# A change to a kernel

A Trainium2 kernel in raw Bass. Each change is traced through the code before it is run; then its result is given, and at the end why.

## The inputs

From the reference program:

~~~python
kernel_name = 'mk_early_fusion_d1_tok_img256_r4_139581'
~~~

The reference program's inputs, by name, type and shape:

~~~text
x: float32 [64, 64, 75, 3]
txt: float32 [64, 32, 64]
L0_tok_A: float32 [75, 75]
L0_tok_W0: float32 [3, 128]
L0_tok_b0: float32 [128]
L0_tok_g0: float32 [128]
L0_tok_be0: float32 [128]
L0_tok_m0: float32 [128]
L0_tok_v0: float32 [128]
L0_tok_W1: float32 [128, 128]
L0_tok_b1: float32 [128]
L0_tok_g1: float32 [128]
L0_tok_be1: float32 [128]
L0_tok_m1: float32 [128]
L0_tok_v1: float32 [128]
L0_tok_W2: float32 [128, 64]
L0_tok_b2: float32 [64]
L0_tok_g2: float32 [64]
L0_tok_be2: float32 [64]
L0_tok_m2: float32 [64]
L0_tok_v2: float32 [64]
L0_attn_Wq: float32 [64, 64]
L0_attn_bq: float32 [64]
L0_attn_Wk: float32 [64, 64]
L0_attn_bk: float32 [64]
L0_attn_Wv: float32 [64, 64]
L0_attn_bv: float32 [64]
L0_ffn_ln_w: float32 [64]
L0_ffn_ln_b: float32 [64]
L0_ffn_W: float32 [64, 64]
L0_ffn_b: float32 [64]
~~~

## The kernel

This version passes the check below. Parts that the changes do not touch are left out, as marked.

~~~python
from contextlib import ExitStack
import numpy as np
import concourse.bass as bass
from concourse import mybir
F32 = mybir.dt.float32
F16 = mybir.dt.float16
BF16 = mybir.dt.bfloat16
I32 = mybir.dt.int32
ALU = mybir.AluOpType
ACT = mybir.ActivationFunctionType
AX_X = mybir.AxisListType.X
RMAX = bass.bass_isa.ReduceOp.max
P = 128
B, T, V, CIN = 64, 64, 75, 3
FRAMES = B * T
C = 128
D = 64
TXT = 32
S = T + TXT
EPS = 1e-5
QUART = 4
GF = 5
GV = GF * V
PAIRS = QUART // 2
# ... lines 25 to 27 left out
HC = CHUNKS // 2 * C
GROUPS = 205
QF = GROUPS * GF
# ... lines 31 to 35 left out
FCH = 6
FR = B * S // P // FCH
# ... lines 38 to 42 left out
BANDW = sum(w for f, w in SPAN)
# ... lines 44 to 53 left out
def build(nc, x_v, txt, AT, A, W0T, W1, W2, par01, par1, par2, weights, out):
    zs = nc.dram_tensor("z_rows", [GROUPS, 2, 2, CIN, PAIRS * HC], F16, kind="Internal").ap()
    h2_dram = nc.dram_tensor("h2_rows", [B * S, D], F32, kind="Internal").ap()
    ctx = ExitStack()
    def sb(name, shape, dt=F32):
        return ctx.enter_context(nc.sbuf_tensor(name, shape, dt))
    def sem(name):
        return ctx.enter_context(nc.semaphore(name))
    with ctx:
        ps = ctx.enter_context(nc.psum_tensor("ps", [P, 8, 512], F32))
        AThi = sb("AThi", [P, BANDW], F16)
        ATlo = sb("ATlo", [P, BANDW], F16)
        abar = sb("abar", [P, GF, V])
        W0K = sb("W0K", [P, C], F16)
        W1hi = sb("W1hi", [P, C], F16)
        W1lo = sb("W1lo", [P, C], F16)
        W1s = sb("W1s", [P, C])
        negb1 = sb("negb1", [P, 1])
        W2s = sb("W2s", [P, D])
        b2row = sb("b2row", [P, D])
# ... lines 74 to 86 stand in the diff
    for half in range(2):
        eng.dma_start(zst[HALF * half:HALF * half + 4 * CIN, par],
# ... lines 89 to 95 stand in the diff
        def sem(name):
            return ctx.enter_context(nc.semaphore(name))
        XW = QUART * GF * CIN * ZF
        ZP = CIN * ZF
# ... lines 100 to 121 left out
        bpart = sb("bpart", [P, 3], F16)
        ones = sb("ones", [P, P])
# ... lines 124 to 136 left out
        chain = sem("vector_chain")
        id_made = sem("ident_made")
        var_ready = sem("var_ready")
        root_ready = sem("root_ready")
# ... lines 141 to 168 left out
        with nc.Block() as block:
# ... lines 170 to 179 left out
            def _(sp):
                for k in range(ZK):
                    if k == 2:
                        sp.wait_ge(loaded, NPAR * 16)
                    sp.dma_start(xs[:, k, :], x_v[:, k]).then_inc(x_loaded[k], 16)
                band_half(sp, 0)
                sp.wait_ge(zst_clear, 1)
                for k in range(ZK):
                    store_z(sp, z_stored[k][0], k, (0, 1), False)
                    if k < 2:
                        for stored in z_stored[0]:
                            sp.wait_ge(stored, ZSTORES * 16)
                        fetch(sp, zs, zst, zst_loaded, k, k)
            @block.scalar
            def _(act):
# ... lines 195 to 199 left out
                act.dma_start(row1[:].rearrange("p i c -> p (i c)"),
                              par1.rearrange("i c -> (i c)").partition_broadcast(P)).then_inc(loaded, 16)
                act.dma_start(row2[:].rearrange("p i c -> p (i c)"),
                              par2.rearrange("i c -> (i c)").partition_broadcast(P)).then_inc(loaded, 16)
                act.dma_start(w2[:], W2).then_inc(loaded, 16)
                def z_whole(n):
                    act.wait_ge(z_ready, n + 1)
                    k, q = divmod(n, QUART)
                    nc.scalar.activation(zf[0:ZP, k, :, q // 2, :, q % 2, :],
                                         ps[0:ZP, n % BANKS, 0:GP].rearrange("p (h t e) -> p h t e", h=2, e=HALF),
                                         ACT.Identity).then_inc(zf_done, 1)
                def roots():
                    act.wait_ge(var_ready, 3)
                    nc.scalar.activation(rc[:, 1, :], rc[:, 0, :], ACT.Sqrt).then_inc(root_ready, 1)
                    nc.scalar.activation(r1[:, 1, :], r1[:, 0, :], ACT.Sqrt).then_inc(root_ready, 1)
                    nc.scalar.activation(r2[:, 1, :], r2[:, 0, :], ACT.Sqrt).then_inc(root_ready, 1)
                def z_high(k):
                    act.wait_ge(zf_done, (k + 1) * QUART)
                    nc.scalar.activation(high(k), whole(k), ACT.Identity,
                                         scale=sz[0:ZP, :]).then_inc(zhi_done, 1)
# ... lines 220 to 227 left out
                for half in range(2):
                    act.wait_ge(band_loaded[half], len(pieces) * 16)
                nc.scalar.activation(AThi[:], band[:], ACT.Identity, scale=sc[:, 4:5]).then_inc(hi_made, 1)
                z_high(1)
                nc.scalar.activation(W1hi[:], w1[:], ACT.Identity, scale=sc[:, 7:8]).then_inc(hi_made, 1)
# ... lines 233 to 237 left out
            @block.gpsimd
            def _(pool):
                pool.memset(band[:], 0.0).then_inc(band_clear, 1)
                pool.memset(ident[:], 0.0).then_inc(id_made, 1)
                pool.wait_ge(id_made, 1)
                pool.affine_select(out=ident[:], in_=ident[:], compare_op=ALU.not_equal, fill=1.0, base=0,
                                   pattern=[[-1, P]], channel_multiplier=1).then_inc(id_made, 1)
                band_half(pool, 1)
# ... lines 246 to 251 stand in the diff
                    store_z(pool, z_stored[k][1], k, (2,), True)
            @block.vector
            def _(dve):
                done = [0]
                def link(ins):
                    done[0] += 1
                    ins.then_inc(chain, 1)
                    dve.wait_ge(chain, done[0])
                def together(steps):
                    for ins in steps:
                        ins.then_inc(chain, 1)
                    done[0] += len(steps)
                    dve.wait_ge(chain, done[0])
# ... lines 265 to 276 left out
                v_.tensor_scalar(rc[:, 0, :], cols[:, :, 4], EPS, None, ALU.add).then_inc(var_ready, 1)
                v_.tensor_scalar(r1[:, 0, :], row1[:, 4, :], EPS, None, ALU.add).then_inc(var_ready, 1)
                v_.tensor_scalar(r2[:, 0, :], row2[:, 4, :], EPS, None, ALU.add).then_inc(var_ready, 1)
                x_max(1)
                dve.wait_ge(root_ready, 3)
# ... lines 282 to 347 left out
                for i, src in enumerate((part[:, 0, :], part[:, 0, :], part[:, 1, :], part[:, 1, :], bpart[:])):
                    v_.tensor_copy(stack[:].rearrange("p (h r) -> p h r", h=2)[:, :, 3 * i:3 * i + 3],
                                   src.rearrange("p (one r) -> p one r", one=1).to_broadcast([P, 2, 3])).then_inc(stack_ready, 1)
# ... lines 351 to 364 left out
            def _(pe):
# ... lines 366 to 379 left out
                for n in range(ZN):
                    mix_input(n)
                    if n == 3:
                        pe.wait_ge(pool_filled, 1)
                        pe.wait_ge(abar_ready, 1)
                        nc.tensor.matmul(ps[:, BANKS, 0:1], ones[0:V, :], acol[:, 1:2], start=True, stop=True)
                        pe.wait_ge(loaded, NPAR * 16)
                        nc.tensor.matmul(ps[:, BANKS, 2 * C:2 * C + V], ones[0:V, :], a_rows[:], start=True, stop=True).then_inc(asum_ready, 1)
                    if n == 11:
                        pe.wait_ge(cvec_ready, 1)
                        nc.tensor.matmul(ps[:, BANKS, D:2 * D], cvec[:], w2[:], start=True, stop=True).then_inc(const_ready, 1)
                    if n == 15:
# ... lines 392 to 398 stand in the diff
        def sem(name):
            return ctx.enter_context(nc.semaphore(name))
        y0hi = sb("y0hi", [P, 2, PAIRS, 2 * HC], F16)
# ... lines 402 to 424 left out
        def steps(eng, body):
            for it in range(3):
                body(it, it % 2, (it - 1) // 2)
            with eng.Fori(1, LAST // 2 - 1) as k:
                body(k * 2 + 1, 1, k)
                body(k * 2 + 2, 0, k)
            body(LAST - 1, 1, LAST // 2 - 1)
            body(LAST, 0, LAST // 2 - 1, last=True)
# ... lines 433 to 438 left out
        with nc.Block() as block:
            @block.sync
            def _(sp):
                for pair in z_stored[1:]:
                    for stored_k in pair:
                        sp.wait_ge(stored_k, ZSTORES * 16)
                def body(it, par, pair, last=False):
                    if not isinstance(it, int) or it + 2 <= LAST:
# ... lines 447 to 452 stand in the diff
                    n = y0_unit(it, p)
                    if late(n, 1):
                        pe.wait_ge(y0f_done, n)
                        pe.wait_ge(y0lo_by_dve, n)
                    pe.wait_ge(zst_loaded[par], loads * (2 * 16))
                    for t in range(CHUNKS // 2):
                        for half in range(2):
                            rows = slice(HALF * half, HALF * half + HALF)
                            c0 = p * HC + t * C
                            last = nc.tensor.matmul(ps[:, Y0B + half, t * C:(t + 1) * C], zst[rows, par, c0:c0 + C],
                                                    W0K[rows, :], start=True, stop=True, skip_group_check=True)
# ... lines 464 to 481 left out
                def layer1(it, par, p):
# ... lines 483 to 489 left out
                    nc.tensor.matmul(o, W1lo[:], z1hi[:, par, p, :], start=False, stop=True).then_inc(y1_ready[0], 1)
# ... lines 491 to 493 left out
                    nc.tensor.matmul(ps[:, Y1B + 1, 0:GV], W1s[:], z1f[:, par, p, :], start=True, stop=True).then_inc(y1_ready[1], 1)
                layer0(0, 0, 1, 1)
                layer0(0, 0, 0, 1)
                def body(it, par, pair, last=False):
                    if not last:
                        layer0(it + 1, 1 - par, 1, pair + 2)
                    mix(it, par, 0)
                    mix(it, par, 1)
                    if not last:
                        layer0(it + 1, 1 - par, 0, pair + 2)
                    if late(it, 1):
                        layer1(it - 1, 1 - par, 1)
                    layer1(it, par, 0)
# ... lines 507 to 509 left out
            def _(act):
# ... lines 511 to 523 left out
                def body(it, par, pair, last=False):
                    if not last:
                        y0_high(it + 1, 1 - par, 1)
                    z1_high(it, par, 0)
                    if not last:
                        y0_high(it + 1, 1 - par, 0)
                    z1_high(it, par, 1)
                steps(act, body)
            @block.gpsimd
            def _(pool):
# ... lines 534 to 537 left out
                def halve(it, par, p):
# ... lines 539 to 542 left out
                    nc.gpsimd.tensor_tensor(y[:, :, U1:2 * U1], y[:, :, U1:2 * U1], y[:, :, 0:U1], ALU.add).then_inc(halved, 1)
                    pool.wait_ge(halved, n + 1)
                    nc.gpsimd.tensor_tensor(y[:, :, U2:V], y[:, :, U2:V], y[:, :, U1:U2], ALU.add).then_inc(quartered, 1)
                y0_low(0, 0, 1)
                y0_low(0, 0, 0)
                def body(it, par, pair, last=False):
                    if not last:
                        y0_low(it + 1, 1 - par, 1)
                    if late(it, 1):
                        halve(it - 1, 1 - par, 0)
                    if not last:
                        y0_low(it + 1, 1 - par, 0)
                    if late(it, 1):
                        halve(it - 1, 1 - par, 1)
# ... lines 557 to 560 left out
            def _(dve):
                def y0_low(it, par, p):
                    dve.wait_ge(y0hi_done, y0_unit(it, p) * 2 + 2)
                    nc.vector.scalar_tensor_tensor(y0lo[:, par, p, HC:2 * HC], ps[:, Y0B + 1, 0:HC], 0.0,
                                                   y0hi[:, par, p, HC:2 * HC], ALU.max, ALU.subtract).then_inc(y0lo_by_dve, 1)
                def z1_low(it, par, p):
                    dve.wait_ge(z1hi_done, pair_unit(it, p) + 1)
                    nc.vector.tensor_tensor(z1lo[:, par, p, :], ps[:, Z1B + 2 * p, 0:GV],
                                            z1hi[:, par, p, :], ALU.subtract).then_inc(z1lo_done, 1)
# ... lines 570 to 574 left out
                def pool_nodes(it, par):
                    dve.wait_ge(quartered, it * PAIRS + PAIRS)
                    nc.vector.tensor_reduce(pooledT[:, :, bass.ds(it * GF, GF)], y1[:, par, :, :, U2:V], AX_X,
                                            ALU.add).then_inc(pooled, 1)
                y0_low(0, 0, 1)
                y0_low(0, 0, 0)
                def body(it, par, pair, last=False):
                    if late(it, 1):
                        weigh(it - 1, 1 - par, 0, 1)
                    if late(it, 2):
                        pool_nodes(it - 2, par)
                    if not last:
                        y0_low(it + 1, 1 - par, 1)
                    z1_low(it, par, 0)
                    if late(it, 1):
                        weigh(it - 1, 1 - par, 1, 0)
                        weigh(it - 1, 1 - par, 1, 1)
                    if not last:
                        y0_low(it + 1, 1 - par, 0)
                    z1_low(it, par, 1)
                    weigh(it, par, 0, 0)
                steps(dve, body)
                weigh(LAST, 0, 0, 1)
                pool_nodes(LAST - 1, 1)
# ... lines 599 to 625 stand in the diff
                attend["sync"](sp)
# ... lines 627 to 773 stand in the diff
    v_ = nc.vector
    NG = 16
    GB = B // NG
    GP = GB // 2
    SCALE = float(D) ** -0.5
    def sb(name, shape, dt=F32):
        return ctx.enter_context(nc.sbuf_tensor(name, shape, dt))
    def sem(name):
        return ctx.enter_context(nc.semaphore(name))
# ... lines 783 to 787 left out
    val = sb("val", [S, B, D])
# ... lines 789 to 794 left out
    h2 = sb("h2", [S, B, D])
# ... lines 796 to 811 left out
    av_ready = sem("av_ready")
    av_done = sem("av_done")
    h2_done = sem("h2_done")
# ... lines 815 to 827 stand in the diff
        return bass.ds(g * n, n)
    def sync(sp):
        ready = 0
        for c in range(FCH):
            need = -(-(c + 1) * P * FR // (GB * S))
            with sp.Fori(ready, need) as g:
                sp.wait_ge(h2_done, g + 1)
                sp.dma_start(h2_dram.rearrange("(b s) d -> s b d", s=S)[:, grp(g)], h2[:, grp(g)]).then_inc(stored, 16)
            sp.wait_ge(stored, need * 16)
            if c >= 1:
# ... lines 838 to 844 stand in the diff
                if not isinstance(g, int) or g >= 1:
                    pool.wait_ge(hn_ready, g)
                nc.gpsimd.tensor_tensor(hc[:], h[:, grp(g), :], spread(mean[:, grp(g)], S, GB),
                                        ALU.subtract).then_inc(centred, 1)
                pool.wait_ge(centred, g + 1)
                if not isinstance(g, int) or g >= 1:
                    pool.wait_ge(hT_ready, g)
                nc.gpsimd.tensor_tensor(hn[:], hc[:], spread(rstd[:, grp(g)], S, GB), ALU.mult).then_inc(hn_ready, 1)
            if on(4):
                g = t - 4
# ... lines 855 to 862 stand in the diff
                pe.wait_ge(prT_done, g + 1)
                if not isinstance(g, int) or g >= 1:
                    pe.wait_ge(av_done, g)
                for i, j in enumerate(ORDER):
                    last = nc.tensor.matmul(ps[0:S, AV, j * D:(j + 1) * D], prT[:, i, :], val[:, bass.ds(g * GB + j, 1), :].rearrange("p one d -> p (one d)"),
                                            start=True, stop=True)
                last.then_inc(av_ready, 1)
            if on(2):
# ... lines 871 to 874 left out
                for j in ORDER:
                    half = slice(D * (j % 2), D * (j % 2) + D)
                    last = nc.tensor.matmul(ps[0:S, SC + j % 2, j // 2 * S:(j // 2 + 1) * S], qT[half, j // 2, :],
                                            kT[half, j // 2, :], start=True, stop=True)
# ... lines 879 to 900 left out
            if on(0):
                g = t
                pe.wait_ge(hn_ready, g + 1)
                if not isinstance(g, int) or g >= 1:
                    pe.wait_ge(hT_done, g)
                for i in range(GP):
# ... lines 907 to 913 stand in the diff
                g = t - 3
                act.wait_ge(prT_ready, g + 1)
                nc.scalar.activation(prT[:].rearrange("p b s -> p (b s)"), ps[0:S, PT, 0:GB * S],
                                     ACT.Identity).then_inc(prT_done, 1)
            if on(1):
                g = t - 1
                act.wait_ge(qk_ready, g + 1)
                for i, o in enumerate((qT, kT)):
                    nc.scalar.activation(o[:].rearrange("p g s -> p (g s)"), ps[:, QK, i * GP * S:(i + 1) * GP * S],
                                         ACT.Identity, bias=bqk[:, i:i + 1]).then_inc(qk_done, 1)
            if on(0):
                g = t
                act.wait_ge(hT_ready, g + 1)
                nc.scalar.activation(hT[:].rearrange("p g s -> p (g s)"), ps[:, HT, 0:GP * S],
                                     ACT.Identity).then_inc(hT_done, 1)
            if on(2):
                g = t - 2
                act.wait_ge(dif_done, g + 1)
                if not isinstance(g, int) or g >= 1:
                    act.wait_ge(den_done, g)
# ... lines 934 to 940 stand in the diff
                dve.wait_ge(av_ready, g + 1)
                dve.wait_ge(inv_done, g + 1)
                v_.tensor_tensor(h2[:, grp(g), :], ps[0:S, AV, 0:GB * D].rearrange("p (b d) -> p b d", d=D),
# ... lines 944 to 949 left out
            if on(3):
                g = t - 3
                dve.wait_ge(exp_done, g + 1)
                v_.tensor_reduce(den[:, grp(g)].rearrange("p (j i) -> p i j", i=2), pr[:].rearrange("p (i j) s -> p i j s", i=2),
                                 AX_X, ALU.add).then_inc(den_done, 1)
            if on(2):
# ... lines 956 to 959 left out
                v_.tensor_tensor(dif[:].rearrange("p (i j) s -> p i j s", i=2), scores,
                                 top[:].rearrange("p (i j one) -> p i j one", i=2, one=1).to_broadcast([S, 2, GP, S]),
                                 ALU.subtract).then_inc(dif_done, 1)
            if on(1):
                g = t - 1
                dve.wait_ge(val_ready, g + 1)
                v_.tensor_tensor(val[:, grp(g), :], ps[0:S, VB, 0:GB * D].rearrange("p (b d) -> p b d", d=D),
                                 bvrow[0:S].rearrange("p (one d) -> p one d", one=1).to_broadcast([S, GB, D]),
                                 ALU.add).then_inc(val_done, 1)
            if on(3):
# ... lines 970 to 978 stand in the diff
    TB = CH
    NG = 6
    N = ITERS * CH
    LAG = 5
    def sb(name, shape, dt=F32):
        return ctx.enter_context(nc.sbuf_tensor(name, shape, dt))
    def sem(name):
        return ctx.enter_context(nc.semaphore(name))
    x0 = sb("x0", [P, CH, W])
    th = sb("th", [P, 2, W])
    g_ = sb("g", [P, NG, CR, D])
    gn = sb("gn", [P, 2, CP, P])
    gT = sb("gT", [P, 2, CP * P])
# ... lines 992 to 1004 stand in the diff
    y0_made = sem("y0_made")
    y_ready = [sem("y_ready_by_tensor"), sem("y_ready_by_vector")]
    g_done = sem("g_done")
# ... lines 1008 to 1015 left out
    def steps(eng, body, before=None):
        for s in range(2 * CH):
            if before and s < CH:
                before(s)
            body(s, s % CH, lambda lag, s=s: s - lag >= 0, lambda lag, s=s: (s - lag) // 2 - CH // 2)
        with eng.Fori(1, ITERS - 1) as it:
            for c in range(CH):
                body(it * CH + CH + c, c, lambda lag: True, lambda lag, c=c: it * (CH // 2) + (c - lag) // 2)
        for s in range(N, N + LAG):
            body(s, s - N, lambda lag, s=s: 0 <= s - lag < N, lambda lag, s=s: (s - lag) // 2 - CH // 2)
# ... lines 1026 to 1031 left out
    def means(pairs, b):
        return pairs[:, b].rearrange("p j (i k) -> p (j i) k", i=2)[:, :, 1]
    def rows(c):
        return h2[:, c, :].rearrange("p (r d) -> p r d", d=D)
# ... lines 1036 to 1039 left out
    def sync(sp):
        for c in range(CH):
            sp.wait_ge(out_done, c + 1)
            sp.dma_start(out_rows[c], h2[:, c, :]).then_inc(stored, 16)
        sp.wait_ge(stored, CH * 16)
    def pool_root(pool, c):
        pool.wait_ge(var0_done, c + 1)
        nc.gpsimd.tensor_tensor(rs0[:, c, :], var0[:, c, :], expo[:], ALU.pow).then_inc(rs0_done, 1)
    def pool_centre(pool, c):
        pool.wait_ge(var0_done, c + 1)
# ... lines 1050 to 1058 stand in the diff
            pool_centre(pool, CENTRE_AT.index(t))
    def gpsimd(pool):
        def before(s):
            if s in LATE_STATS_AT:
                pool_root(pool, EARLY + LATE_STATS_AT.index(s))
        def body(s, c, on, half):
            if on(1):
                n, b = s - 1, (c - 1) % 2
                pool.wait_ge(var_done, n + 1)
                if late(n, 2):
                    pool.wait_ge(gn_done, n - 1)
                nc.gpsimd.tensor_tensor(rs[:, b, :], var[:, b, :], expo[:], ALU.pow).then_inc(rs_done, 1)
        steps(pool, body, before)
    def scalar(act):
        nc.scalar.activation(warm[:], ident[:, 0:1], ACT.Silu)
        def body(s, c, on, half):
            if on(0):
# ... lines 1076 to 1079 left out
                if late(s, CH + 2):
                    act.wait_ge(y_ready[c % 2], half(2) + 1)
# ... lines 1082 to 1085 left out
            if on(1):
# ... lines 1087 to 1089 left out
                else:
                    act.wait_ge(y_ready[cn % 2], half(1) + 1)
                if late(n, NG):
                    act.wait_ge(gn_done, n - NG + 1)
                nc.scalar.activation(g_[:, cn % NG].rearrange("p r d -> p (r d)"), x0[:, cn, :] if opening(n) else ps[:, cn, :],
                                     ACT.Silu).then_inc(g_done, 1)
            if on(4):
# ... lines 1097 to 1100 left out
                nc.scalar.activation(gT[:, b, :], ps[:, TB + b, :], ACT.Identity).then_inc(gT_done, 1)
        steps(act, body)
    def tensor(pe):
        def body(s, c, on, half):
            if on(5):
                n, cn, b = s - 5, (c - 5) % CH, (c - 5) % 2
                pe.wait_ge(gT_done, n + 1)
                nc.tensor.matmul(ps[:, cn, :], ones[:], brow[:], start=True, stop=False, skip_group_check=True)
                for j in range(CP):
                    last = nc.tensor.matmul(ps[:, cn, j * P:(j + 1) * P], gT[:, b, j * P:(j + 1) * P], wf,
                                            start=False, stop=(j == CP - 1), skip_group_check=True)
                last.then_inc(x_ready, 1)
            if on(0) and c % 2 == 0 and not opening(s):
                pe.wait_ge(th_done, s + 1)
                nc.tensor.matmul(ps[:, c, :], pct[:], th[:, c % 2, :], start=False, stop=True,
                                 skip_group_check=True).then_inc(y_ready[0], 1)
            if on(3):
                n, b = s - 3, (c - 3) % 2
                pe.wait_ge(gn_done, n + 1)
                if late(n, 2):
                    pe.wait_ge(gT_done, n - 1)
                for j in range(CP):
                    last = nc.tensor.transpose(ps[:, TB + b, j * P:(j + 1) * P], gn[:, b, j, :], ident[:])
                last.then_inc(gT_ready, 1)
        steps(pe, body)
# ... lines 1126 to 1145 left out
    def vector(dve):
        def before(s):
            if s in LATE_STATS_AT:
                c = EARLY + LATE_STATS_AT.index(s)
                first_statistics(dve, c)
                v_.tensor_tensor(x0[:, c, :].rearrange("p (r d) -> p r d", d=D), rows(c),
                                 spread(means(bs0, c), P, CR), ALU.subtract).then_inc(centred[1], 1)
            if s in LATE_SCALE_AT:
                c = EARLY + LATE_SCALE_AT.index(s)
                dve.wait_ge(centred[1], c - EARLY + 1)
                first_scale(dve, c)
        def body(s, c, on, half):
# ... lines 1158 to 1182 left out
    prepare = {"gpsimd": prepare_pool, "vector": prepare_vector}
    return prepare, {"sync": sync, "gpsimd": gpsimd, "tensor": tensor, "scalar": scalar, "vector": vector}
TOK = ["b", "g", "be", "m", "v"]
def kernel(**inputs):
# ... lines 1187 to 1189 left out
    frames = a["x"].reshape(FRAMES, V, CIN)[np.minimum(np.arange(QUART * QF), FRAMES - 1)]
# ... lines 1191 to 1217 left out
~~~

## The check

Each version is built for the chip and then run in the instruction-level simulator with its race detector on. The run must end, and the outputs must be finite and agree with the reference within bounds. A version can fail by a data race, a semaphore race, a deadlock, NaN or inf, wrong values, a read of memory that it has not written, or a refusal by the build. The simulator fills memory that was never written with NaN and refuses most reads of bytes that still belong to an earlier tile.

## Change 1, to the kernel above

~~~diff
--- before.py
+++ after.py
@@ -74,13 +74,31 @@
         ident = sb("ident", [P, P])
         zst = sb("z_static", [P, 2, PAIRS * HC], F16)
         pooledT = sb("pooledT", [P, QUART, QF])
+        w4 = sb("w4", [P, 4, P])
+        wcol = sb("wcol", [P, 4])
+        wrow = sb("wrow", [P, 2, D])
+        wfT = sb("wfT", [D, D])
+        h = sb("h", [S, B, D])
+        w_clear = sem("w_clear")
+        w_loaded = sem("w_loaded")
+        txt_loaded = sem("txt_loaded")
+        def load_last(eng):
+            W4, w_cols, w_rows = weights
+            eng.dma_start(h[T:S], txt.rearrange("b s d -> s b d")).then_inc(txt_loaded, 16)
+            eng.wait_ge(w_clear, 1)
+            for i in range(2):
+                half = slice(D * i, D * i + D)
+                eng.dma_start(w4[half, :, half], W4).then_inc(w_loaded, 16)
+                eng.dma_start(wcol[half, :], w_cols).then_inc(w_loaded, 16)
+            eng.dma_start(wfT[:], W4[:, 3, :]).then_inc(w_loaded, 16)
+            eng.dma_start(wrow[:].rearrange("p i d -> p (i d)"), w_rows.partition_broadcast(P)).then_inc(w_loaded, 16)
         z_stored = [(sem(f"z_stored_by_sync{k}"), sem(f"z_stored_by_pool{k}")) for k in range(ZK)]
         zst_loaded = [sem(f"z_static_loaded{i}") for i in range(2)]
         with nc.sbuf_tensor("zp", [P, ZK, 2, 2, PAIRS * HC], F16) as zp:
             setup(nc, ps, x_v, AT, A, W0T, W1, W2, par01, par1, par2, zs, zp, zst, z_stored, zst_loaded,
-                  AThi, ATlo, abar, W0K, W1hi, W1lo, W1s, negb1, W2s, b2row, ident)
-            tokenise(nc, ps, zs, zst, z_stored, zst_loaded, pooledT, AThi, ATlo, abar, W0K, W1hi, W1lo, W1s, negb1)
-        fuse(nc, ps, pooledT, h2_dram, txt, weights, W2s, b2row, ident, out)
+                  AThi, ATlo, abar, W0K, W1hi, W1lo, W1s, negb1, W2s, b2row, ident, w4, w_clear)
+            tokenise(nc, ps, zs, zst, z_stored, zst_loaded, pooledT, AThi, ATlo, abar, W0K, W1hi, W1lo, W1s, negb1, load_last)
+        fuse(nc, ps, pooledT, h2_dram, W2s, b2row, ident, w4, wcol, wrow, wfT, h, w_loaded, txt_loaded, out)
 ZSTORES = 2
 def fetch(eng, zs, zst, zst_loaded, it, par):
     src = zs[bass.ds(it, 1)].rearrange("one h w c e -> h (one w c) e")
@@ -89,7 +107,7 @@
                       src[half].rearrange("(one r) e -> one r e", one=1).to_broadcast([2, 2 * CIN, PAIRS * HC])
                       ).then_inc(zst_loaded[par], 16)
 def setup(nc, ps, x_v, AT, A, W0T, W1, W2, par01, par1, par2, zs, zp, zst, z_stored, zst_loaded,
-          AThi, ATlo, abar, W0K, W1hi, W1lo, W1s, negb1, W2s, b2row, ident):
+          AThi, ATlo, abar, W0K, W1hi, W1lo, W1s, negb1, W2s, b2row, ident, w4, w_clear):
     with ExitStack() as ctx:
         def sb(name, shape, dt=F32):
             return ctx.enter_context(nc.sbuf_tensor(name, shape, dt))
@@ -246,6 +264,7 @@
                 pool.memset(ones[:], 1.0).then_inc(pool_filled, 1)
                 pool.memset(stack[:], 0.0).then_inc(pool_filled, 1)
                 pool.memset(zst[:], 1.0).then_inc(zst_clear, 1)
+                pool.memset(w4[:], 0.0).then_inc(w_clear, 1)
                 pool.wait_ge(max_ready, 1)
                 pool.partition_all_reduce(mxa[:], mx[:], P, RMAX).then_inc(max_all, 1)
                 for k in range(ZK):
@@ -392,7 +411,7 @@
                         pe.wait_ge(stack_ready, 5)
                         pe.wait_ge(id_made, 2)
                         nc.tensor.transpose(ps[:, BANKS, C:2 * C], stack[:], ident[:]).then_inc(stack_t, 1)
-def tokenise(nc, ps, zs, zst, z_stored, zst_loaded, pooledT, AThi, ATlo, abar, W0K, W1hi, W1lo, W1s, negb1):
+def tokenise(nc, ps, zs, zst, z_stored, zst_loaded, pooledT, AThi, ATlo, abar, W0K, W1hi, W1lo, W1s, negb1, load_last):
     with ExitStack() as ctx:
         def sb(name, shape, dt=F32):
             return ctx.enter_context(nc.sbuf_tensor(name, shape, dt))
@@ -447,6 +466,7 @@
                         sp.wait_ge(y0_ready, it * PAIRS + PAIRS)
                         fetch(sp, zs, zst, zst_loaded, it + 2, par)
                 steps(sp, body)
+                load_last(sp)
             @block.tensor
             def _(pe):
                 def layer0(it, par, p, loads):
@@ -599,27 +619,25 @@
                 weigh(LAST, 0, 1, 0)
                 weigh(LAST, 0, 1, 1)
                 pool_nodes(LAST, 0)
-def fuse(nc, ps, pooledT, h2_dram, txt, weights, W2s, b2row, ident, out):
+def fuse(nc, ps, pooledT, h2_dram, W2s, b2row, ident, w4, wcol, wrow, wfT, h, w_loaded, txt_loaded, out):
     with ExitStack() as keep:
         def kept(name, shape, dt=F32):
             return keep.enter_context(nc.sbuf_tensor(name, shape, dt))
-        w4 = kept("w4", [P, 4, P])
         wq, wk, wv, wf = (w4[:, i, :] for i in range(4))
-        wcol = kept("wcol", [P, 4])
-        wrow = kept("wrow", [P, 2, D])
         bqk, bvrow = wcol[:, 0:2], wrow[:, 0, :]
         pct = kept("pct", [P, P])
         ones = kept("ones_b", [P, P], BF16)
         brow = kept("brow", [P, FW], BF16)
+        expo = kept("expo", [P, FR])
         h2r = kept("h2r", [P, FCH, FW])
         h2_loaded = keep.enter_context(nc.semaphore("h2_loaded"))
-        h = kept("h", [S, B, D])
-        mean = kept("mean", [S, B])
+        pairs = kept("bn_pairs_h", [S, B // 2, 6])
+        mean = pairs[:].rearrange("p j (i k) -> p (j i) k", i=2)[:, :, 1]
         rstd = kept("rstd", [S, B])
-        tokens(nc, ps, pooledT, txt, weights, W2s, b2row, ident, w4, wcol, wrow,
-               pct, ones, brow, h, mean, rstd)
         with nc.Block() as block:
-            prepare, last_pass = feed_forward(nc, keep, ps, h2r, h2_loaded, ident, wf, pct, ones, brow, out)
+            prepare, last_pass = feed_forward(nc, keep, ps, h2r, h2_loaded, ident, wf, pct, ones, brow, expo, out)
+            token = tokens(nc, keep, ps, pooledT, W2s, b2row, ident, w4, wcol, wrow, wfT, w_loaded, txt_loaded,
+                           pct, ones, brow, expo, h, pairs, rstd)
             attend = attention(nc, keep, ps, h2_dram, h2r, h2_loaded, ident, wq, wk, wv, bqk, bvrow, h, mean, rstd)
             @block.sync
             def _(sp):
@@ -627,147 +645,147 @@
                 last_pass["sync"](sp)
             @block.gpsimd
             def _(pool):
-                attend["gpsimd"](pool, prepare["gpsimd"])
+                token["gpsimd"](pool)
+                attend["gpsimd"](pool, token["gpsimd_step"], prepare["gpsimd"])
                 last_pass["gpsimd"](pool)
             @block.tensor
             def _(pe):
-                attend["tensor"](pe)
+                token["tensor"](pe)
+                attend["tensor"](pe, token["tensor_step"])
                 last_pass["tensor"](pe)
             @block.scalar
             def _(act):
+                token["scalar"](act)
                 attend["scalar"](act)
                 last_pass["scalar"](act)
             @block.vector
             def _(dve):
-                attend["vector"](dve, prepare["vector"])
+                token["vector"](dve)
+                attend["vector"](dve, token["vector_step"], prepare["vector"])
                 last_pass["vector"](dve)
-def tokens(nc, ps, pooledT, txt, weights, W2s, b2row, ident, w4, wcol, wrow,
-           pct, ones, brow, h, mean, rstd):
-    W4, w_cols, w_rows = weights
+def tokens(nc, ctx, ps, pooledT, W2s, b2row, ident, w4, wcol, wrow, wfT, w_loaded, txt_loaded,
+           pct, ones, brow, expo, h, pairs, rstd):
     wf, ln_w, ln_b, bf = w4[:, 3, :], wcol[:, 2:3], wcol[:, 3:4], wrow[:, 1, :]
     v_ = nc.vector
-    NT = FRAMES // P
-    TG = 4
     BG = 8
+    NT = B // BG
+    AHEAD = 3
+    MEANS = 4
+    NW = 6
     frames = pooledT[:].rearrange("p q f -> p (q f)")
-    with ExitStack() as ctx:
-        def sb(name, shape, dt=F32):
-            return ctx.enter_context(nc.sbuf_tensor(name, shape, dt))
-        def sem(name):
-            return ctx.enter_context(nc.semaphore(name))
-        halves = sb("halves", [P, P])
-        wfT = sb("wfT", [D, D])
-        lbx = sb("lbx", [D, P])
-        bres = sb("bres", [P, 2, D])
-        bpart = sb("bias_part", [P, D], BF16)
-        bs = sb("bn_parts_h", [S, B, 6])
-        st = sb("st", [S, 6, B])
-        w_clear = sem("w_clear")
-        w_loaded = sem("w_loaded")
-        txt_loaded = sem("txt_loaded")
-        chain = sem("vector_chain2")
-        tok_ready = sem("tok_ready")
-        tok_done = sem("tok_done")
-        wl_ready = sem("wl_ready")
-        mean_ready = sem("mean_ready")
-        var_ready = sem("var_ready2")
-        root_ready = sem("root_ready2")
-        with nc.Block() as block:
-            @block.sync
-            def _(sp):
-                sp.dma_start(h[T:S], txt.rearrange("b s d -> s b d")).then_inc(txt_loaded, 16)
-            @block.scalar
-            def _(act):
-                act.wait_ge(w_clear, 1)
-                for i in range(2):
-                    half = slice(D * i, D * i + D)
-                    act.dma_start(w4[half, :, half], W4).then_inc(w_loaded, 16)
-                    act.dma_start(wcol[half, :], w_cols).then_inc(w_loaded, 16)
-                act.dma_start(wfT[:], W4[:, 3, :]).then_inc(w_loaded, 16)
-                act.dma_start(wrow[:].rearrange("p i d -> p (i d)"), w_rows.partition_broadcast(P)).then_inc(w_loaded, 16)
-                act.wait_ge(var_ready, 1)
-                nc.scalar.activation(st[:, 2, :], st[:, 1, :], ACT.Sqrt).then_inc(root_ready, 1)
-            @block.vector
-            def _(dve):
-                done = [0]
-                def link(ins):
-                    done[0] += 1
-                    ins.then_inc(chain, 1)
-                    dve.wait_ge(chain, done[0])
-                v_.memset(w4[:], 0.0).then_inc(w_clear, 1)
-                link(v_.memset(halves[:], 0.0))
-                for i in range(2):
-                    link(v_.memset(halves[D * i:D * i + D, D * i:D * i + D], 1.0 / D))
-                v_.memset(ones[:], 1.0)
-                v_.tensor_scalar(pct[:], ident[:], 0.01, None, ALU.mult)
-                link(v_.memset(brow[:], 0.0))
-                dve.wait_ge(txt_loaded, 16)
-                def fold_weights():
-                    dve.wait_ge(w_loaded, 6 * 16)
-                    link(v_.tensor_scalar(wf, wf, ln_w, D ** 0.5, ALU.mult, ALU.mult))
-                    v_.tensor_copy(lbx[:], ln_b[0:D].to_broadcast([D, P])).then_inc(wl_ready, 1)
-                    dve.wait_ge(mean_ready, 1)
-                    link(v_.tensor_tensor(wf, wf, ps[:, 4, 0:P], ALU.subtract))
-                    dve.wait_ge(mean_ready, 2)
-                    link(v_.tensor_tensor(bres[:, 0, :], bf, ps[:, 5, 0:D], ALU.add))
-                    for i in range(3):
-                        r = slice(32 * i, 32 * i + 1)
-                        v_.tensor_copy(brow[r, :].rearrange("p (r d) -> p r d", d=D),
-                                       bres[r, i % 2, :].rearrange("p (one d) -> p one d", one=1).to_broadcast([1, FR, D]))
-                        if i < 2:
-                            link(v_.tensor_copy(bpart[:], bres[:, i % 2, :]))
-                            link(v_.tensor_tensor(bres[:, 1 - i % 2, :], bres[:, i % 2, :], bpart[:], ALU.subtract))
-                def finish(g):
-                    dve.wait_ge(tok_ready, g + 1)
-                    v_.tensor_tensor(h[0:T, g * BG:(g + 1) * BG, :],
-                                     ps[0:T, 2 + g % 2, :].rearrange("p (b d) -> p b d", b=BG),
-                                     b2row[0:T].rearrange("p (one d) -> p one d", one=1).to_broadcast([T, BG, D]),
-                                     ALU.add).then_inc(tok_done, 1)
-                    dve.wait_ge(tok_done, g + 1)
-                    for b in range(g * BG, (g + 1) * BG):
-                        last = v_.bn_stats(bs[:, b, :], h[:, b, :])
-                    return last
-                for g in range(NT // TG):
-                    if g == 2:
-                        fold_weights()
-                    if g >= 2:
-                        finish(g - 2)
-                finish(NT // TG - 2)
-                link(finish(NT // TG - 1))
-                v_.tensor_tensor(st[:, 0, :], bs[:, :, 1], bs[:, :, 4], ALU.add).then_inc(chain, 1)
-                v_.tensor_tensor(st[:, 5, :], bs[:, :, 2], bs[:, :, 5], ALU.add).then_inc(chain, 1)
-                done[0] += 2
-                link(v_.tensor_tensor(st[:, 3, :], bs[:, :, 1], bs[:, :, 4], ALU.subtract))
-                v_.tensor_scalar(mean[:], st[:, 0, :], 0.5, None, ALU.mult)
-                link(v_.scalar_tensor_tensor(st[:, 4, :], st[:, 3, :], D / 4.0, st[:, 3, :], ALU.mult, ALU.mult))
-                link(v_.tensor_tensor(st[:, 5, :], st[:, 5, :], st[:, 4, :], ALU.add))
-                v_.tensor_scalar(st[:, 1, :], st[:, 5, :], 1.0 / D, EPS, ALU.mult, ALU.add).then_inc(var_ready, 1)
-                dve.wait_ge(root_ready, 1)
-                inverse_root(link, v_, st[:, 2, :], st[:, 1, :], rstd[:], st[:, 4, :])
-            @block.tensor
-            def _(pe):
-                def means():
-                    pe.wait_ge(wl_ready, 1)
-                    nc.tensor.matmul(ps[:, 4, 0:P], halves[:], wf, start=True, stop=True).then_inc(mean_ready, 1)
-                    nc.tensor.matmul(ps[:, 5, 0:D], lbx[:], wfT[:], start=True, stop=True).then_inc(mean_ready, 1)
-                def make_tokens(g):
-                    if g >= 2:
-                        pe.wait_ge(tok_done, g - 1)
-                    for j in range(BG):
-                        b = g * BG + j
-                        last = nc.tensor.matmul(ps[0:T, 2 + g % 2, j * D:(j + 1) * D], frames[:, b * T:(b + 1) * T],
-                                                W2s[:], start=True, stop=True)
-                    last.then_inc(tok_ready, 1)
-                for g in range(NT // TG):
-                    make_tokens(g)
-                    if g == 1:
-                        means()
-def inverse_root(link, v_, root, x, out, tmp):
-    link(v_.reciprocal(out, root))
-    link(v_.tensor_tensor(tmp, out, out, ALU.mult))
-    link(v_.tensor_tensor(tmp, tmp, x, ALU.mult))
-    link(v_.tensor_scalar(tmp, tmp, -0.5, 1.5, ALU.mult, ALU.add))
-    link(v_.tensor_tensor(out, out, tmp, ALU.mult))
+    square = pairs[:].rearrange("p j (i k) -> p (j i) k", i=2)[:, :, 2]
+    def sb(name, shape, dt=F32):
+        return ctx.enter_context(nc.sbuf_tensor(name, shape, dt))
+    def sem(name):
+        return ctx.enter_context(nc.semaphore(name))
+    halves = sb("halves", [P, P])
+    lbx = sb("lbx", [D, P])
+    bres = sb("bres", [P, 2, D])
+    bpart = sb("bias_part", [P, D], BF16)
+    var = sb("var64_h", [S, B])
+    chain = sem("vector_chain2")
+    halves_clear = sem("halves_clear")
+    filled = sem("constants_filled")
+    pct_made = sem("pct_made")
+    tok_ready = sem("tok_ready")
+    tok_done = sem("tok_done")
+    bn_made = sem("bn_made_h")
+    var_ready = sem("var_ready2")
+    rstd_ready = sem("rstd_ready")
+    wl_ready = sem("wl_ready")
+    mean_ready = sem("mean_ready")
+    w_eight = sem("w_times_eight")
+    folded = sem("folded")
+    def bank(g):
+        return 7 - g if g < AHEAD else 7
+    def batches(g):
+        return slice(g * BG, (g + 1) * BG)
+    def make_tokens(pe, g):
+        if g >= AHEAD:
+            pe.wait_ge(tok_done, g if g > AHEAD else 1)
+        for j in range(BG):
+            b = g * BG + j
+            last = nc.tensor.matmul(ps[0:T, bank(g), j * D:(j + 1) * D], frames[:, b * T:(b + 1) * T],
+                                    W2s[:], start=True, stop=True)
+        last.then_inc(tok_ready, 1)
+    def tensor(pe):
+        for g in range(AHEAD):
+            make_tokens(pe, g)
+        pe.wait_ge(wl_ready, 1)
+        pe.wait_ge(filled, 2)
+        nc.tensor.matmul(ps[:, MEANS, 0:P], halves[:], wf, start=True, stop=True).then_inc(mean_ready, 1)
+        nc.tensor.matmul(ps[:, MEANS, P:P + D], lbx[:], wfT[:], start=True, stop=True).then_inc(mean_ready, 1)
+        pe.wait_ge(w_eight, 1)
+    def tensor_step(pe, t):
+        if t == 2:
+            pe.wait_ge(folded, 1)
+            pe.wait_ge(pct_made, 1)
+        if t == 3:
+            pe.wait_ge(tok_done, AHEAD)
+        if t % 2 == 0 and 2 <= t and t // 2 + 2 < NT:
+            make_tokens(pe, t // 2 + 2)
+    def scalar(act):
+        nc.scalar.activation(pct[:], ident[:], ACT.Identity, scale=0.01).then_inc(pct_made, 1)
+        act.wait_ge(w_loaded, NW * 16)
+        nc.scalar.activation(w4[:, 0:3, :], w4[:, 0:3, :], ACT.Identity, scale=D ** 0.5).then_inc(w_eight, 1)
+    def gpsimd(pool):
+        pool.memset(expo[:], -0.5)
+        pool.memset(ones[:], 1.0)
+        pool.memset(brow[:], 0.0)
+        pool.memset(halves[:], 0.0).then_inc(halves_clear, 1)
+        pool.wait_ge(halves_clear, 1)
+        for i in range(2):
+            pool.memset(halves[D * i:D * i + D, D * i:D * i + D], 1.0 / D).then_inc(filled, 1)
+        pool.wait_ge(filled, 2)
+    def gpsimd_step(pool, t):
+        if t % 2 == 0 and t // 2 < NT:
+            g = t // 2
+            pool.wait_ge(var_ready, g + 1)
+            nc.gpsimd.tensor_tensor(rstd[:, batches(g)], var[:, batches(g)], expo[0:S, 0:BG], ALU.pow).then_inc(rstd_ready, 1)
+            pool.wait_ge(rstd_ready, g + 1)
+    def finish(dve, g):
+        dve.wait_ge(tok_ready, g + 1)
+        v_.tensor_tensor(h[0:T, batches(g), :], ps[0:T, bank(g), :].rearrange("p (b d) -> p b d", b=BG),
+                         b2row[0:T].rearrange("p (one d) -> p one d", one=1).to_broadcast([T, BG, D]),
+                         ALU.add).then_inc(tok_done, 1)
+        dve.wait_ge(tok_done, g + 1)
+        for j in range(g * BG // 2, (g + 1) * BG // 2):
+            last = v_.bn_stats(pairs[:, j, :], h[:, 2 * j:2 * j + 2, :].rearrange("p i d -> p d i"))
+        last.then_inc(bn_made, 1)
+        dve.wait_ge(bn_made, g + 1)
+        v_.tensor_scalar(var[:, batches(g)], square[:, batches(g)], D * EPS, None, ALU.add).then_inc(var_ready, 1)
+    def vector(dve):
+        done = [0]
+        def link(ins):
+            done[0] += 1
+            ins.then_inc(chain, 1)
+            dve.wait_ge(chain, done[0])
+        def fold_weights():
+            dve.wait_ge(w_loaded, NW * 16)
+            link(v_.tensor_scalar(wf, wf, ln_w, D ** 0.5, ALU.mult, ALU.mult))
+            v_.tensor_copy(lbx[:], ln_b[0:D].to_broadcast([D, P])).then_inc(wl_ready, 1)
+            dve.wait_ge(mean_ready, 1)
+            link(v_.tensor_tensor(wf, wf, ps[:, MEANS, 0:P], ALU.subtract))
+            dve.wait_ge(mean_ready, 2)
+            link(v_.tensor_tensor(bres[:, 0, :], bf, ps[:, MEANS, P:P + D], ALU.add))
+            dve.wait_ge(filled, 2)
+            for i in range(3):
+                r = slice(32 * i, 32 * i + 1)
+                last = v_.tensor_copy(brow[r, :].rearrange("p (r d) -> p r d", d=D),
+                                      bres[r, i % 2, :].rearrange("p (one d) -> p one d", one=1).to_broadcast([1, FR, D]))
+                if i < 2:
+                    link(v_.tensor_copy(bpart[:], bres[:, i % 2, :]))
+                    link(v_.tensor_tensor(bres[:, 1 - i % 2, :], bres[:, i % 2, :], bpart[:], ALU.subtract))
+            last.then_inc(folded, 1)
+        dve.wait_ge(txt_loaded, 16)
+        for g in range(2):
+            finish(dve, g)
+        fold_weights()
+    def vector_step(dve, t):
+        if t % 2 == 1 and (t + 3) // 2 < NT:
+            finish(dve, (t + 3) // 2)
+    return {"tensor": tensor, "tensor_step": tensor_step, "scalar": scalar, "gpsimd": gpsimd, "gpsimd_step": gpsimd_step,
+            "vector": vector, "vector_step": vector_step}
 def spread(ap, rows, n):
     return ap.rearrange("p (n one) -> p n one", one=1).to_broadcast([rows, n, D])
 def attention(nc, ctx, ps, h2_dram, h2r, h2_loaded, ident, wq, wk, wv, bqk, bvrow, h, mean, rstd):
@@ -815,13 +833,11 @@
     stored = sem("h2_stored")
     HT, QK, VB, SC, PT, AV = 0, 1, 2, 3, 5, 6
     ORDER = [j for i in range(2) for j in range(i, GB, 2)]
-    def steps(eng, body, after=None):
-        for t in range(4):
-            body(t, lambda lag, t=t: t - lag >= 0)
-        with eng.Fori(4, 10) as t:
-            body(t, lambda lag: True)
-        for t in range(10, NG + 4):
-            body(t, lambda lag, t=t: t - lag < NG)
+    def steps(eng, body, before=None, after=None):
+        for t in range(NG + 4):
+            if before:
+                before(eng, t)
+            body(t, lambda lag, t=t: 0 <= t - lag < NG)
             if after:
                 after(eng, t)
     def grp(g, n=GB):
@@ -838,7 +854,7 @@
                 sp.wait_ge(h2_loaded, c * 16)
             sp.dma_start(h2r[:, c, :], h2_dram.rearrange("(c p n) d -> c p (n d)", c=FCH, p=P)[c]).then_inc(h2_loaded, 16)
             ready = need
-    def gpsimd(pool, prepare):
+    def gpsimd(pool, token, prepare):
         def body(t, on):
             if on(0):
                 g = t
@@ -855,8 +871,8 @@
                 pool.wait_ge(av_done, g + 1)
                 nc.gpsimd.tensor_tensor(h2[:, grp(g), :], h2[:, grp(g), :], h[:, grp(g), :],
                                         ALU.add).then_inc(h2_done, 1)
-        steps(pool, body, prepare)
-    def tensor(pe):
+        steps(pool, body, token, prepare)
+    def tensor(pe, token):
         def body(t, on):
             if on(4):
                 g = t - 4
@@ -907,7 +923,7 @@
                     last = nc.tensor.transpose(ps[:, HT, i * S:(i + 1) * S],
                                                hn[:, 2 * i:2 * i + 2, :].rearrange("p b d -> p (b d)"), ident[0:S, 0:S])
                 last.then_inc(hT_ready, 1)
-        steps(pe, body)
+        steps(pe, body, token)
     def scalar(act):
         def body(t, on):
             if on(3):
@@ -934,7 +950,7 @@
                 nc.scalar.activation(pr[:].rearrange("p b s -> p (b s)"), dif[:].rearrange("p b s -> p (b s)"),
                                      ACT.Exp, scale=SCALE).then_inc(exp_done, 1)
         steps(act, body)
-    def vector(dve, prepare):
+    def vector(dve, token, prepare):
         def body(t, on):
             if on(4):
                 g = t - 4
@@ -970,9 +986,9 @@
                 g = t - 3
                 dve.wait_ge(den_done, g + 1)
                 v_.reciprocal(inv[:, grp(g)], den[:, grp(g)]).then_inc(inv_done, 1)
-        steps(dve, body, prepare)
+        steps(dve, body, token, prepare)
     return {"sync": sync, "gpsimd": gpsimd, "tensor": tensor, "scalar": scalar, "vector": vector}
-def feed_forward(nc, ctx, ps, h2, h2_loaded, ident, wf, pct, ones, brow, out):
+def feed_forward(nc, ctx, ps, h2, h2_loaded, ident, wf, pct, ones, brow, expo, out):
     v_ = nc.vector
     CH, CR, W = FCH, FR, FW
     CP = CR // 2
@@ -992,13 +1008,11 @@
     bs, bs0 = (sb(f"bn_pairs{i}", [P, n, CP, 6]) for i, n in enumerate((2, CH)))
     var, var0 = (sb(f"var64_{i}", [P, n, CR]) for i, n in enumerate((2, CH)))
     rs, rs0 = (sb(f"rs_{i}", [P, n, CR]) for i, n in enumerate((2, CH)))
-    expo = sb("expo", [P, CR])
     warm = sb("warm", [P, 1])
     bn0 = sem("bn_done0")
     var0_done = sem("var_done0")
     rs0_done = sem("rs_done0")
     centred = [sem("centred0_by_pool"), sem("centred0_by_vector")]
-    expo_made = sem("expo_made")
     x0_ready = sem("x0_ready")
     x_ready = sem("x_ready")
     th_done = sem("th_done")
@@ -1050,9 +1064,6 @@
         nc.gpsimd.tensor_tensor(x0[:, c, :].rearrange("p (r d) -> p r d", d=D), rows(c),
                                 spread(means(bs0, c), P, CR), ALU.subtract).then_inc(centred[0], 1)
     def prepare_pool(pool, t):
-        if t == 10:
-            pool.memset(expo[:], -0.5).then_inc(expo_made, 1)
-            pool.wait_ge(expo_made, 1)
         if t in STATS_AT:
             pool_root(pool, STATS_AT.index(t))
         if t in CENTRE_AT:
~~~

### Trace

1. Hunks in order.
- `build`: `w4`, `wcol`, `wrow`, `wfT`, `h` and sems `w_clear`, `w_loaded`, `txt_loaded` move to the outer scope; new `load_last`.
- `setup`: takes `w4`, `w_clear`; Pool adds `memset(w4)`.
- `tokenise`: SP calls `load_last` after its loop.
- `fuse`: new `expo` [P, FR] and `pairs` [S, 32, 6]; `mean` becomes a view of `pairs`; `tokens` joins the attention block.
- `tokens`: PSUM banks 7, 6, 5, then 7, and `MEANS` = 4; paired `bn_stats`; `rstd` by Pool `pow`; `w4[:, 0:3]` scaled by 8; memsets of `expo`, `ones`, `brow`, `halves` move to Pool, `pct` to ACT.
- Attention `steps`: fully unrolled, with `before` and `after` hooks.
- `feed_forward`: `expo` passed in; `expo_made` and its wait removed.

2. `load_last`. It increments `w_loaded` 2×2 + 2 = 6 times by 16, which matches `NW * 16` = 96. `eng.wait_ge(w_clear, 1)` puts the `w4` loads after the Pool memset. The readers wait on 96 (ACT, DVE) and on `txt_loaded` ≥ 16 (DVE). PE reads `wfT` after `wl_ready`, which follows DVE's wait on 96. These orders hold through full counts.

3. SBUF space. `h` is 64×64×4 = 16384 B per partition, `w4` 2048, `wrow` 512, `wfT` 256, `wcol` 16: about 19 KiB now live through `setup` and `tokenise`. The allocations there are left out, so no total can be formed.

4. Token banks by hand. NT = 8. PE makes g = 0, 1, 2 in banks 7, 6, 5. `tensor_step` makes g = 3 at t = 2, g = 4 at t = 4, up to g = 7 at t = 10, all in bank 7. For g = 3 the wait is `tok_done` ≥ 1 (g = 0 has read bank 7); for g = 4 it is ≥ 4 (g = 3 read); for g = 7 it is ≥ 7. Bank 6 is AV, first written at t = 4, and bank 5 is PT; `pe.wait_ge(tok_done, AHEAD)` at t = 3 stands before those, if the PT transposes (left out) run at lag 3 as ACT's copy does. Bank 4 is `SC + 1`, first written at t = 2, after `pe.wait_ge(folded, 1)`. On bank 4, is DVE's read of `ps[:, MEANS, 0:P]` after `mean_ready` ≥ 1 concurrent with the second matmul, writing `P:P + D` of the same bank?

5. Follow that question. PE issues both matmuls back to back: the first increments `mean_ready` to 1, the second to 2. DVE does `dve.wait_ge(mean_ready, 1)` and then reads `ps[:, MEANS, 0:P]` on all 128 partitions. The second matmul has stationary `lbx` [D, P], so it writes all 128 partitions of bank 4, columns 128 to 191. No wait holds it behind DVE's read, and DVE waits for 2 only after the `link`. The old code wrote these to `ps[:, 4]` and `ps[:, 5]`, separate banks. The Trainium skill, "PSUM — Partial Sum Buffer", states that two engines on one bank and quadrant collide even at disjoint columns. This is an unordered PE write against a DVE read in one bank: a bank conflict.

6. `expo` on Pool. `pool.memset(expo[:], -0.5)` carries no increment. The removed code had `.then_inc(expo_made, 1)` and a wait. The first read is `tensor_tensor(rstd, var, expo[0:S, 0:BG], pow)` at t = 0, after `pool.wait_ge(filled, 2)`. Does completion of the later `halves` memsets imply completion of the `expo` memset? The Trainium skill, "GPSIMD Engine Reference", says each core starts its share of the next instruction once it finishes its share of the earlier one, and that completion needs all eight cores; `halves_clear` comes from a 128-partition memset, so every core has finished `expo`, `ones` and `brow` by then. DVE's writes to `brow` follow `dve.wait_ge(filled, 2)`, and PE reads `ones` after `pe.wait_ge(filled, 2)`. The old code covered `ones` the same indirect way, through a later `link`. The order rests on the per-core FIFO and the wait on `halves_clear`; the `expo` memset has no increment of its own. FR = 64×96/128/6 = 8 = BG, so the slice fits.

7. `finish` schedule and deadlock. DVE finishes g = 0, 1 first, then g = 2 at t = 1, g = 3 at t = 3, up to g = 7 at t = 11. Pool computes `rstd` for g at t = 2g, waiting `var_ready` ≥ g + 1, and attention groups 2g, 2g + 1 (GB = 4) need batches 8g to 8g + 7, which match. `finish(3)` needs PE's t = 2 step, which needs `folded`, `pct_made` and `tok_done` ≥ 1, all from the prologues. PE at t = 3 needs `tok_done` ≥ 3, from DVE's t = 1 hook, needing only `tok_ready` ≥ 3. PE at t = 4 needs `finish(3)`, at DVE's t = 3 hook, behind DVE bodies up to t = 2, which depend on PE work up to t = 2. Pool at t = 14 needs `finish(7)` at DVE t = 11. Every wait of the hooks on another engine points to an earlier step or a prologue, so the hooks add no cycle.

8. Statistics. `bn_stats` reads `h[:, 2j:2j+2, :]` as `p d i`, so the two batches interleave and the two triples of `pairs` are taken as one batch each; `means(pairs, b)` in `feed_forward` uses index 1 alike. The old code used fields 2 and 5 as sums of squared deviations, so `var` = M2 + 64·EPS and `rstd` = (64·(v + EPS))^-0.5 = true value / 8. Scaling `wq`, `wk`, `wv` by 8 restores it; biases are added afterwards and stay unscaled. PE waits on `w_eight` before attention. ACT writes slices 0 to 2, DVE slice 3, which are disjoint bytes. Values agree.

9. Same-engine order in `finish`. The add is followed by `wait_ge(tok_done, g + 1)`, the `bn_stats` group by `wait_ge(bn_made, g + 1)`, with the increment on the last only, as the old `link(finish(...))` had. Pool reads `mean` and `h` after `var_ready`. In `fold_weights`, `folded` rides on the last `brow` copy, which follows the linked reads of bank 4.

10. Hook change. `after` now runs for t = 0 to 19 instead of 10 to 19. `STATS_AT` and `CENTRE_AT` are left out; `prepare_pool` acts only for t listed in them. Pool's operands are all SBUF, and the ACT scalings use immediates, both legal.

11. Weighing. Counts, values and wait cycles close. The fault that stands on printed lines is step 5: on every schedule nothing orders the second `MEANS` matmul against DVE's read of bank 4, and it arises in the prologue of the merged block. The unincremented Pool memsets of step 6 are a second possible race of the same class. A space refusal (step 3) would come earlier but cannot be shown. The forecast is a data race by PSUM bank conflict on bank 4.

Verdict before the run: it fails with a data race (chance of passing: 22 in 100).

### Result

The version failed with a data race.

~~~text
PsumBankConflict: PSUM bank conflict (core 0): DVE READ(ps) and the earlier PE WRITE(ps) both use PSUM bank 4, partitions 0-31, and nothing orders them: the earlier instruction is PE instruction #18990 and engine DVE is only synchronized with PE instructions through #18989.
Prior Instruction I-2373 :  PE Matmult out=[dt.float32@ps_set+2176:[[4096, 128], [1, 64]]] in=[dt.float32@wfT_set:[[64, 64], [1, 64]], dt.float32@lbx_set:[[128, 64], [1, 128]]] start_tensor_calc=True stop_tensor_calc=True tile_size=(64, 128) tile_position=(0, 0)  update:S[mean_ready]++1
Current Instruction I-3510 : DVE TensorTensor wait:S[mean_ready]>=1 out=[dt.float32@w4_set+384:[[512, 128], [1, 128]]] in=[dt.float32@w4_set+384:[[512, 128], [1, 128]], dt.float32@ps_set+2048:[[4096, 128], [1, 128]]] op=AluOpType.subtract  update:S[vector_chain2]++1
~~~

## Trying a fix

Step 5 found this fault. I-2373 is the second `MEANS` matmul, PE #18990: `ps_set+2176` is 2048 + `P`, bank 4. I-3510 is the `wf` subtract, whose `S[mean_ready]>=1` reaches only #18989. The subtract must wait for both matmuls, hence for 2.

~~~diff
--- before.py
+++ after.py
@@ -765,7 +765,6 @@
             link(v_.tensor_scalar(wf, wf, ln_w, D ** 0.5, ALU.mult, ALU.mult))
             v_.tensor_copy(lbx[:], ln_b[0:D].to_broadcast([D, P])).then_inc(wl_ready, 1)
-            dve.wait_ge(mean_ready, 1)
+            dve.wait_ge(mean_ready, 2)
             link(v_.tensor_tensor(wf, wf, ps[:, MEANS, 0:P], ALU.subtract))
-            dve.wait_ge(mean_ready, 2)
             link(v_.tensor_tensor(bres[:, 0, :], bf, ps[:, MEANS, P:P + D], ALU.add))
             dve.wait_ge(filled, 2)
~~~

The count 2 comes from the second matmul, so both PE writes of bank 4 finish before either DVE read. PE issues that matmul without waiting for the subtract, so no cycle arises, and `folded` still holds PE off bank 4 until the reads are over. No count or space changes. The remaining risk is a later fault hidden by the first, in the merged hooks or behind left-out lines such as `STATS_AT`; the printed waits there close. Chance of passing: 83 in 100.

The patched version passed the check.

The run confirms that waiting for 2 removes the conflict and that no second fault shows in the simulator; the patched version was not run on a chip. The patch cures the fault. It gives up the overlap of the subtract with the second matmul, which one shared bank cannot allow. To keep that overlap, the second product would need its own bank: bank 3 is first written by attention at t = 2, behind `pe.wait_ge(folded, 1)`.

## Why change 1 failed

The deciding rule is in the Trainium skill, "PSUM — Partial Sum Buffer": two engines on one bank and quadrant collide even at disjoint columns, with an error status and mostly wrong data for the reader, so a run on a chip would also go wrong whenever the two overlap. Before the change the same waits were safe, because the products lay in separate banks, `ps[:, 4, 0:P]` and `ps[:, 5, 0:D]`.

The trace in hindsight. Step 5 decided it. Step 1 is false in one detail: the memset of `expo` did not move to Pool, since `prepare_pool` already issued it there at t = 10; it only moved to the start of Pool's stream in the merged block. The space doubt of step 3 is settled: the build accepted the kernel. Step 11 is wrong to count the Pool memsets without increments as a second possible race: as step 6 had shown, each core finishes its share of them before its share of the first `halves` memset, and `halves_clear` needs all eight cores. They stand unchanged in the patched version, which passed. That pass also bears out steps 7 and 8 in the simulator. Step 4 rested on the left-out PT transposes, step 8 on a field layout of `bn_stats` inferred from other code, step 10 on the left-out `STATS_AT` and `CENTRE_AT`.

To carry over. When a change packs two matmul outputs into one PSUM bank, check that each read by another engine is ordered against every matmul write to the same bank and quadrant, not only against the write of its own columns. Either the read waits for the write, or the write waits for the read.
